# A change to a kernel

A Trainium2 kernel in raw Bass for eight cores. Each change is traced through the code before it is run; then its result is given, and at the end why.

## The inputs

From the reference program:

~~~python
kernel_name = 'mk_sandwich_d1_jaxref_1024_6b115f'
def setup_inputs(seed: int = 0):
    np.random.seed(seed)
    _w = jnp.asarray
    def _L0_attn_setup():
        import jax, jax.numpy as jnp
        import numpy as np
        N_HEADS = 16
        key = jax.random.key(seed)
        k_x, k_q, k_k, k_v, k_o = jax.random.split(key, 5)
        N, S, D = (8, 4096, 1024)
        scale = 0.02
        return {'x': jax.random.normal(k_x, (N, S, D), dtype=jnp.float32), 'Wq': jax.random.normal(k_q, (D, D), dtype=jnp.float32) * scale, 'Wk': jax.random.normal(k_k, (D, D), dtype=jnp.float32) * scale, 'Wv': jax.random.normal(k_v, (D, D), dtype=jnp.float32) * scale, 'Wo': jax.random.normal(k_o, (D, D), dtype=jnp.float32) * scale, 'bo': jnp.zeros((D,), dtype=jnp.float32)}
    _L0_attn_in = _L0_attn_setup()
    def _L0_ffn_setup():
        import jax, jax.numpy as jnp
        import numpy as np
        from jax import lax
        T, B, I, M, O = (256, 64, 1024, 1024, 1024)
        def _xavier(key, shape):
            fan_out, fan_in = shape
            limit = float(np.sqrt(6.0 / (fan_in + fan_out)))
            return jax.random.uniform(key, shape, jnp.float32, -limit, limit)
        key = jax.random.key(seed)
        ks = jax.random.split(key, 9)
        x = jax.random.normal(ks[0], (T, B, I), jnp.float32)
        return {'x': x, 'wf': _xavier(ks[1], (M, I)), 'uf': _xavier(ks[2], (M, M)), 'bf': jnp.zeros((M,), jnp.float32), 'wi': _xavier(ks[3], (M, I)), 'ui': _xavier(ks[4], (M, M)), 'bi': jnp.zeros((M,), jnp.float32), 'wc': _xavier(ks[5], (M, I)), 'uc': _xavier(ks[6], (M, M)), 'bc': jnp.zeros((M,), jnp.float32), 'wo': _xavier(ks[7], (O, I)), 'uo': _xavier(ks[8], (O, M)), 'bo': jnp.zeros((O,), jnp.float32), 'in_c': jnp.zeros((M,), jnp.float32)}
    _L0_ffn_in = _L0_ffn_setup()
    _d = {
        "L0_attn_x": _L0_attn_in["x"],
        "L0_attn_Wq": _L0_attn_in["Wq"],
        "L0_attn_Wk": _L0_attn_in["Wk"],
        "L0_attn_Wv": _L0_attn_in["Wv"],
        "L0_attn_Wo": _L0_attn_in["Wo"],
        "L0_attn_bo": _L0_attn_in["bo"],
        "L0_ffn_wf": _L0_ffn_in["wf"],
        "L0_ffn_uf": _L0_ffn_in["uf"],
        "L0_ffn_bf": _L0_ffn_in["bf"],
        "L0_ffn_wi": _L0_ffn_in["wi"],
        "L0_ffn_ui": _L0_ffn_in["ui"],
        "L0_ffn_bi": _L0_ffn_in["bi"],
        "L0_ffn_wc": _L0_ffn_in["wc"],
        "L0_ffn_uc": _L0_ffn_in["uc"],
        "L0_ffn_bc": _L0_ffn_in["bc"],
        "L0_ffn_wo": _L0_ffn_in["wo"],
        "L0_ffn_uo": _L0_ffn_in["uo"],
        "L0_ffn_bo": _L0_ffn_in["bo"],
        "L0_ffn_in_c": _L0_ffn_in["in_c"],
    }
    _x0 = _d["L0_attn_x"]
    _d["L0_attn_x"] = jax.random.normal(jax.random.fold_in(jax.random.key(seed), 1), (8, 4096, 1024), dtype=_x0.dtype)
    del _x0
    return _d
~~~

## The kernel

This version passes the check below. Parts that the changes do not touch are left out, as marked.

~~~python
import numpy as np
import ml_dtypes
import concourse.bass as bass
import concourse.mybir as mybir
from concourse.bass_utils import run_bass_kernel_spmd
F32 = mybir.dt.float32
BF16 = mybir.dt.bfloat16
AF = mybir.ActivationFunctionType
AL = mybir.AluOpType
AX = mybir.AxisListType.X
D = 1024
NB = 8
NT = 4
NCORES = 8
EPS = 1e-5
NG = 128
FW = ("wf", "uf", "wi", "ui", "wc", "uc", "wo2", "uo2")
def head_groups():
    return ([("V", 0, i % 4, i // 4) for i in range(8)]
            + [("K", 0, i // 2, i % 2) for i in range(8)]
            + [("Q", 0, i // 2, i % 2) for i in range(8)])
def fill(n, i):
    if n == NB - 1:
        return ("F", 0, i // 3, i % 3)
    if n == NB - 2:
        if i < 8:
            return ("V", n + 1, i // 2, i % 2)
        return ("K" if i < 16 else "Q", n + 1, i % 4, i // 4 % 2)
    tt, j = i // 6, i % 6
    if j < 2:
        return ("V", n + 1, tt, j)
    return ("KQ"[tt % 2], n + 1, j - 2, tt // 2)
def slot_groups(G):
    if G >= NG:
        return {128: [("Z", 7, 2, 0), ("Z", 7, 2, 1)],
                130: [("Z", 7, 3, 0), ("Z", 7, 3, 1)]}.get(G, [])
    n, s = G // 16, G % 16
    zt, zh = s // 4, s % 4
    first = zt * 6 + (0, 1, 2, 4)[zh]
    out = [fill(n, i) for i in range(first, first + (1 if zh < 2 else 2))]
    if zh < 2 and (zt >= 2 or n > 0):
        out.append(("Z", n - 1, 2 + zt, zh) if zt < 2 else ("Z", n, zt - 2, zh))
    if n == 6 and s in MV_SLOTS:
        out.append(("M", 0, MV_SLOTS[s], 0))
    return out
MV_SLOTS = {8: 1, 11: 0, 13: 2}
F0_SLOT = {}
for _s in range(16):
    for _k in [k for k in slot_groups(112 + _s) if k[0] == "F" and k[3] == 2]:
        F0_SLOT[_k[2]] = _s
BIG = head_groups() + [k for G in range(NG + 3) for k in slot_groups(G)]
BN = {k: b for b, k in enumerate(BIG)}
ACT_CNT = []
DVE_CNT = []
for _k in BIG:
    ACT_CNT.append((ACT_CNT[-1] if ACT_CNT else 0) + (_k[0] in "VKQF"))
    DVE_CNT.append((DVE_CNT[-1] if DVE_CNT else 0) + (_k[0] in "KQZM"))
def hpos(hq):
    if hq < 16:
        return (hq // 4) * 4 + (hq + 2) % 4
    return hq
def hq_xw(v, half):
    return 4 * v + half if v < 4 else 16 + 2 * (v - 4) + half
def hq_cu(tt, half):
    return 4 * tt + 2 + half
def build():
    nc = bass.Bass("TRN2", target_bir_lowering=False)
    def din(name, shape, dt=F32):
        return nc.dram_tensor(name, shape, dt, kind="ExternalInput").ap()
    def dscr(name, shape, dt):
        return nc.dram_tensor(name, shape, dt, kind="Internal").ap()
# ... lines 72 to 81 left out
    out_d = nc.dram_tensor("out", [32, 128, D], F32, kind="ExternalOutput").ap()
# ... lines 83 to 88 left out
    BASE = 16512
    pos = [BASE]
    def region(size):
        o = pos[0]
        pos[0] += size
        assert pos[0] <= 229368
        return o
    def at(name, shape, dt, off):
        return nc.alloc_sbuf_tensor_at(name, shape, dt, offset=off)
    oWQ, oWK, oWV, oWO = (region(16384) for _ in range(4))
    oQ0, oQ1, oK0, oK1 = (region(16384) for _ in range(4))
    oXZ = region(16384)
    oXLN = region(4096)
    oXT = region(16384)
    oVT = region(16384)
    oP = region(12288)
    oBO = region(4096)
    oXR = region(8192)
    oM = region(1728)
    oEXL = region(2048)
    wq, wk, wv, wo = (at(n, [128, 8192], BF16, o) for n, o in
                      (("wq", oWQ), ("wk", oWK), ("wv", oWV), ("wo", oWO)))
    qst = [at(f"qst{i}", [128, 8192], BF16, o) for i, o in enumerate((oQ0, oQ1))]
    kst = [at(f"kst{i}", [128, 8192], BF16, o) for i, o in enumerate((oK0, oK1))]
    xin = [at(f"xin{i}", [128, D], F32, oXZ + 4096 * i) for i in range(2)]
    zb = [at(f"zb{i}", [128, D], F32, oXZ + 8192 + 4096 * i) for i in range(2)]
    xln = [at(f"xln{i}", [128, D], BF16, oXLN + 2048 * i) for i in range(2)]
    xT = [at(f"xT{i}", [128, 4096], BF16, oXT + 8192 * i) for i in range(2)]
    vtok = [at(f"vtok{i}", [128, D], BF16, oVT + 2048 * i) for i in range(2)]
    vst = [at(f"vst{i}", [128, 16, 128], BF16, oVT + 4096 + 4096 * i) for i in range(3)]
    vhead = [at(f"vhead{i}", [128, D], BF16, oP + 2048 * i) for i in range(4)]
    xhead = [xin[0], xin[1], zb[0], zb[1]]
    p32 = [at(f"p32_{i}", [128, 512], F32, oP + 2048 * i) for i in range(2)]
    pn = [at(f"pn{i}", [128, 512], BF16, oP + 4096 + 1024 * i) for i in range(2)]
    pt = [at(f"pt{i}", [128, 512], BF16, oP + 6144 + 1024 * i) for i in range(2)]
    zT = [at(f"zT{i}", [128, D], BF16, oP + 8192 + 2048 * i) for i in range(2)]
    bo_bc = at("bo_bc", [128, D], F32, oBO)
    ez = at("ez", [128, D], F32, oXR)
    exr = at("exr", [128, D], F32, oXR + 4096)
    exl = at("exl", [128, D], BF16, oEXL)
    xrb = [at(f"xrb{i}", [128, D], F32, oP + 4096 * i) for i in range(2)]
    xln2 = [at(f"xln2_{i}", [128, D], BF16, oP + 8192 + 2048 * i) for i in range(2)]
    xl = ([at(f"xl{i}", [128, D], BF16, oXZ + 2048 * i) for i in range(4)]
          + [xln[0], xln[1], vtok[0], vtok[1]])
    mo = [oM]
    def misc(name, shape, dt):
        n = shape[1] * (4 if dt is F32 else 2)
        o = mo[0]
        mo[0] += (n + 31) // 32 * 32
        assert mo[0] <= oM + 1728
        return at(name, shape, dt, o)
    ident = misc("ident_sb", [128, 128], BF16)
    bvec = [misc(f"bvec{i}", [128, 8], F32) for i in range(4)]
# ... lines 142 to 161 left out
    hmv, hrs, hnm = ([at(f"{nm_}{i}", [128, w], F32, oHM + 96 * j + 32 * i) for i in range(3)]
                     for j, (nm_, w) in enumerate((("hmv", 4), ("hrs", 2), ("hnm", 2))))
    fwt = [at(n, [128, 8192], BF16, o) for n, o in
           zip(FW[:7], (oWV, oK0, oWK, oQ1, oWQ, oK1, oWO))]
    ust = {0: at("ustf", [128, 8192], BF16, oWV), 1: at("usti", [128, 8192], BF16, oWV),
           2: at("ustc", [128, 8192], BF16, oWK)}
    uo2 = [at(f"uo2_{i}", [128, 4096], BF16, o) for i, o in enumerate((oVT + 8192, oP))]
    gat = [[at(f"{n}{i}", [128, 512], F32, o) for n, o in zip(("tf", "ti", "tg"), offs)]
           for i, offs in enumerate(((oXZ, oXZ + 2048, oXZ + 4096), (oXZ + 6144, oXLN, oXLN + 2048)))]
    cst = at("cst", [128, 4096], F32, oQ0)
    cbf = [at("cbf0", [128, 4096], BF16, oVT), at("cbf1", [128, 4096], BF16, oXR)]
    cu = [at(f"cu{i}", [128, D], F32, oQ0 + 4096 * i) for i in range(4)]
    hbuf = [at(f"hbuf{i}", [128, D], F32, o) for i, o in
            enumerate((oXZ, oXZ + 4096, oXLN, oXZ + 8192, oXZ + 12288, oP + 8192))]
    h1 = [at(f"h1_{i}", [128, D], F32, (oK0, oQ1, oK1)[i // 4] + 4096 * (i % 4))
          for i in range(12)]
    hx = {5: at("hx5", [128, 4096], BF16, oWV), 4: at("hx4", [128, 4096], BF16, oWV + 8192),
# ... lines 179 to 181 left out
    def ps(name):
        return nc.alloc_psum_tensor(name, [128, 512], F32)
# ... lines 184 to 186 left out
    psT = nc.alloc_psum_tensor("ps_t", [128, 1024], BF16)
    fbank = [psS[0], psS[1], big[(len(BIG) - 3) % 3], big[(len(BIG) - 2) % 3]]
    hbank = fbank + [psO[0], psO[1]]
    def sem(name):
        return nc.alloc_semaphore(name)
    d_x = [sem(f"d_x{i}") for i in range(2)]
    d_c = sem("d_c")
    d_xh = [sem(f"d_xh{i}") for i in range(4)]
    d_vh = sem("d_vh")
    d_id, d_b = sem("d_id"), sem("d_b")
    d_w = {k: sem(f"d_w{k}") for k in ("V0", "V1", "K0", "K1", "Q0", "Q1", "Z")}
    d_vs = [sem(f"d_vs{i}") for i in range(2)]
    d_vl = [sem(f"d_vl{i}") for i in range(3)]
    d_zs = [sem(f"d_zs{i}") for i in range(2)]
# ... lines 201 to 210 left out
    d_ho = [sem(f"d_ho{i}") for i in range(12)]
    s_ms, s_cst = sem("s_ms"), sem("s_cst")
    s_bs, s_bn, s_rs, s_ap = sem("s_bs"), sem("s_bn"), sem("s_rs"), sem("s_ap")
    s_t1, s_t1e = sem("s_t1"), sem("s_t1e")
    s_big, e_act, e_dve = sem("s_big"), sem("e_act"), sem("e_dve")
# ... lines 216 to 225 left out
    ZLAST = {u: BN[("Z", u // 4, u % 4, 1)] for u in range(32)}
    def tensor(t):
        def group(key):
            kind, n, i, half = key
            b = BN[key]
            bank = big[b % 3]
            if b >= 3:
                if BIG[b - 3][0] in "VKQF":
                    t.wait_ge(e_act, ACT_CNT[b - 3])
                if BIG[b - 3][0] in "KQZM":
                    t.wait_ge(e_dve, DVE_CNT[b - 3])
            if kind == "V":
                if half == 0:
                    t.wait_ge(s_t1e, n * 4 + i + 1)
                if n == 0 and i == 0:
                    t.wait_ge(d_w[f"V{half}"], 16)
                for ft in range(8):
                    mm = t.matmul(bank[:], xT[n % 2][:, ft * 512 + i * 128:ft * 512 + (i + 1) * 128],
                                  wv[:, ft * D + half * 512:ft * D + half * 512 + 512],
                                  start=ft == 0, stop=ft == 7)
            elif kind in "KQ":
                w = wk if kind == "K" else wq
                if i == 0:
                    t.wait_ge(s_t1e, n * 4 + 2 * half + 2)
                if n == 0 and half == 0 and i % 2 == 0:
                    t.wait_ge(d_w[f"{kind}{i // 2}"], 16)
                for e in range(2):
                    c = 2 * i + e
                    for ft in range(8):
                        mm = t.matmul(bank[:, e * 256:(e + 1) * 256],
                                      w[:, ft * D + c * 128:ft * D + (c + 1) * 128],
                                      xT[n % 2][:, ft * 512 + half * 256:ft * 512 + half * 256 + 256],
                                      start=ft == 0, stop=ft == 7)
            elif kind == "F":
                if i == 0:
                    t.wait_ge(d_fw[2 * half], 16)
                    t.wait_ge(p_t2e, 4)
                for ft in range(8):
                    mm = t.matmul(bank[:], fwt[2 * half][:, ft * D + i * 128:ft * D + (i + 1) * 128],
                                  xT[0][:, ft * 512:(ft + 1) * 512], start=ft == 0, stop=ft == 7)
            elif kind == "M":
                t.wait_ge(d_us[i], 16)
                t.wait_ge(s_cst, 1)
                for mt in range(8):
                    for m2 in range(8):
                        mm = t.matmul(bank[:, mt:mt + 1],
                                      ust[i][:, m2 * D + mt * 128:m2 * D + (mt + 1) * 128],
                                      c0b[:, m2:m2 + 1], start=m2 == 0, stop=m2 == 7)
            else:
                u = n * 4 + i
                if half == 0:
                    t.wait_ge(s_oe, 2 * u + 2)
                    if u == 0:
                        t.wait_ge(d_w["Z"], 16)
                for ft in range(8):
                    mm = t.matmul(bank[:], zT[u % 2][:, ft * 128:(ft + 1) * 128],
                                  wo[:, ft * D + half * 512:ft * D + half * 512 + 512],
                                  start=ft == 0, stop=ft == 7)
            mm.then_inc(s_big, 1)
# ... lines 285 to 303 left out
        def values(G):
# ... lines 305 to 311 left out
            for e in range(2):
                a = 2 * uu + e
                for par in range(2):
                    mm = t.matmul(psO[k % 2][:, (a % 4) * 128:(a % 4 + 1) * 128],
                                  vst[u % 3][:, par * 8 + a, :],
                                  pt[G % 2][:, (par * 2 + e) * 128:(par * 2 + e + 1) * 128],
                                  start=par == 0, stop=par == 1)
            mm.then_inc(s_pv, 1)
        def flip1(u):
            t.wait_ge(s_ap, u + 1)
            if u >= 1:
                t.wait_ge(s_t1e, u)
            if u == 0:
                t.wait_ge(d_id, 16)
            for ft in range(8):
                mm = t.transpose(psT[:, ft * 128:(ft + 1) * 128],
                                 xln[u % 2][:, ft * 128:(ft + 1) * 128], ident[:])
            mm.then_inc(s_t1, 1)
        def flip2(u):
            if u < 8:
                t.wait_ge(d_xl[u // 4], 64)
                src = xl[u]
            else:
                t.wait_ge(p_ap, u + 1)
                src = xln2[u % 2]
            if u == 0:
                t.wait_ge(s_t1e, 32)
            else:
                t.wait_ge(p_t2e, u)
            for ft in range(8):
                mm = t.transpose(psT[:, ft * 128:(ft + 1) * 128],
                                 src[:, ft * 128:(ft + 1) * 128], ident[:])
            mm.then_inc(p_t2, 1)
        for u in range(4):
            flip1(u)
        for i, key in enumerate(head_groups()):
            group(key)
            if i in (12, 14, 17, 19):
                flip1(4 + (12, 14, 17, 19).index(i))
        def w_part(n, k):
            q = (n - 1) * 24 + k
            mt, gi = k // 3, k % 3
            if q < 2:
                t.wait_ge(s_exp, NG - 1 + q)
            elif q < 4:
                t.wait_ge(e_dve, DVE_CNT[len(BIG) - 5 + q])
            else:
                t.wait_ge(g_ev, q - 3)
            if k == 0:
                t.wait_ge(p_t2e, 4 * n + 4)
            for ft in range(8):
                t.matmul(fbank[q % 4][:],
                         fwt[2 * gi][:, ft * D + mt * 128:ft * D + (mt + 1) * 128],
                         xT[n % 2][:, ft * 512:(ft + 1) * 512], start=ft == 0, stop=False)
        def u_part(n, k):
            q = (n - 1) * 24 + k
            mt, gi = k // 3, k % 3
            if q < 3:
                t.wait_ge(d_fw[2 * gi + 1], 16)
            for m2 in range(8):
                if k == 0:
                    t.wait_ge(s_cb, 8 * (n - 1) + m2 + 1)
                mm = t.matmul(fbank[q % 4][:],
                              fwt[2 * gi + 1][:, m2 * D + mt * 128:m2 * D + (mt + 1) * 128],
                              cbf[n % 2][:, m2 * 512:(m2 + 1) * 512], start=False, stop=m2 == 7)
            mm.then_inc(s_f, 1)
        for G in range(NG):
# ... lines 379 to 382 left out
            scores(G)
            for key in gs[1:]:
                group(key)
            if G >= 3:
                values(G - 3)
            if n < 6 and s % 4 == 3:
                flip1((n + 2) * 4 + s // 4)
            if n == 6 and s in (2, 5, 8, 11):
                flip2((2, 5, 8, 11).index(s))
            if n == 7 and s in (0, 2, 4, 6):
                flip2(4 + s // 2)
# ... lines 394 to 414 left out
        def h_free(hq):
            if hq < 4:
                t.wait_ge(g_ev, 165 + hq)
            elif hq >= 6:
                t.wait_ge(h_ev, hpos(hq - 6) + 1)
# ... lines 420 to 451 left out
    def vector(v):
        def stats1a(u):
            r = u % 2
            xi = xhead[u % 4] if u < 8 else xin[r]
            if u < 8:
                v.wait_ge(d_xh[u % 4], 16 * (u // 4 + 1))
            else:
                v.wait_ge(d_x[r], 16 * (u // 2 - 3))
            v.bn_stats(bst[r][:, 0:6], xi[:, 0:512])
        def stats1b(u):
            r = u % 2
            xi = xhead[u % 4] if u < 8 else xin[r]
            v.bn_stats(bst[r][:, 6:12], xi[:, 512:1024]).then_inc(s_bs, 1)
            v.wait_ge(s_bs, u + 1)
            v.bn_aggr(mv[r][:], bst[r][:]).then_inc(s_bn, 1)
        def stats1(u):
            stats1a(u)
            stats1b(u)
        def apply1(u):
            r = u % 2
            v.wait_ge(s_rs, u + 1)
            if u >= 2:
                v.wait_ge(s_t1, u - 1)
            xi = xhead[u % 4] if u < 8 else xin[r]
            v.tensor_scalar(xln[r][:], xi[:], mv[r][:, 0:1], rs_[r][:],
                            AL.subtract, AL.mult).then_inc(s_ap, 1)
        def flip1_out(u):
            n, tt = u // 4, u % 4
            v.wait_ge(s_t1, u + 1)
            dst = xT[n % 2][:].rearrange("p (f t) -> p f t", f=8)[:, :, tt * 128:(tt + 1) * 128]
            v.tensor_copy(dst, psT[:].rearrange("p (f t) -> p f t", f=8)).then_inc(s_t1e, 1)
        def evict(key):
            kind, n, i, half = key
            b = BN[key]
            bank = big[b % 3]
            if kind in "VF":
                return
            v.wait_ge(s_big, b + 1)
            if kind == "M":
                if i < 2:
                    v.scalar_tensor_tensor(b0[i][:], bank[:, 0:8], 0.5, hb[i][:],
                                           AL.mult, AL.add).then_inc(e_dve, 1)
                else:
                    v.tensor_tensor(b0[2][:], bank[:, 0:8], bvec[2][:], AL.add).then_inc(e_dve, 1)
                return
            if kind == "Z":
                u = n * 4 + i
                if half == 0 and u >= 2:
                    v.wait_ge(d_zs[u % 2], 16 * (u // 2))
                if u == 0:
                    v.wait_ge(d_b, 16 * 5)
                c = slice(half * 512, half * 512 + 512)
                v.tensor_tensor(zb[u % 2][:, c], bank[:], bo_bc[:, c],
                                AL.add).then_inc(e_dve, 1)
            else:
                st = kst if kind == "K" else qst
                dst = st[n % 2][0:64, :].rearrange("p (t h) -> p t h", h=16)[
                    :, half * 256:(half + 1) * 256, 8 + 2 * i:10 + 2 * i]
                src = bank[64:128, :].rearrange("p (c t) -> p t c", c=2)
                if kind == "K":
                    v.tensor_copy(dst, src).then_inc(e_dve, 1)
                else:
                    v.tensor_scalar(dst, src, 0.125, None, AL.mult).then_inc(e_dve, 1)
        def recip(G):
            v.wait_ge(s_exp, G + 1)
            v.reciprocal(rl[G % 2][:], ls[G % 2][:]).then_inc(s_rc, 1)
        def rowmax(G):
            v.wait_ge(s_s, G + 1)
            v.reduce_max(nm[G % 2][:], psS[G % 2][:].rearrange("p (k c) -> p k c", k=4),
                         axis=AX, negate=True).then_inc(s_rm, 1)
        def ptrans(G):
            v.wait_ge(s_nrm, G + 1)
            if G >= 2:
                v.wait_ge(s_pv, G - 1)
            v.transpose(pt[G % 2][:], pn[G % 2][:]).then_inc(s_tr, 1)
        def post_stats_a(u):
            r = u % 2
            z = ez if u < 8 else zb[r]
            if u < 8:
                v.wait_ge(d_ez, 16 * (u + 1))
            else:
                v.wait_ge(d_lz[r], 32 * (u // 2 - 3))
            v.bn_stats(bst1[r][:, 0:6], z[:, 0:512])
        def post_stats_b(u):
            r = u % 2
            z = ez if u < 8 else zb[r]
            v.bn_stats(bst1[r][:, 6:12], z[:, 512:1024]).then_inc(p_bs1, 1)
            v.wait_ge(p_bs1, u + 1)
            v.bn_aggr(mv1[r][:], bst1[r][:]).then_inc(p_bn1, 1)
        def post_stats(u):
            post_stats_a(u)
            post_stats_b(u)
        def post_x1(u):
            r = u % 2
            v.wait_ge(p_n1, u + 1)
            v.tensor_tensor(xrb[r][:], xrb[r][:], zb[r][:], AL.add).then_inc(p_x1, 1)
        def post_stats2_a(u):
            r = u % 2
            x1 = exr if u < 8 else xrb[r]
            v.wait_ge(p_x1, u + 1)
            v.bn_stats(bst2[r][:, 0:6], x1[:, 0:512])
        def post_stats2_b(u):
            r = u % 2
            x1 = exr if u < 8 else xrb[r]
            v.bn_stats(bst2[r][:, 6:12], x1[:, 512:1024]).then_inc(p_bs2, 1)
            v.wait_ge(p_bs2, u + 1)
            v.bn_aggr(mv2[r][:], bst2[r][:]).then_inc(p_bn2, 1)
        def post_stats2(u):
            post_stats2_a(u)
            post_stats2_b(u)
# ... lines 562 to 574 left out
        def flip2_out(u):
            n, tt = u // 4, u % 4
            v.wait_ge(p_t2, u + 1)
            if tt == 0 and n >= 2:
                v.wait_ge(d_xs[n % 2], 16 * (n // 2))
            dst = xT[n % 2][:].rearrange("p (f t) -> p f t", f=8)[:, :, tt * 128:(tt + 1) * 128]
            v.tensor_copy(dst, psT[:].rearrange("p (f t) -> p f t", f=8)).then_inc(p_t2e, 1)
        def cell(n, mt):
            i = n * 8 + mt
            tf, ti, tg = (x[:] for x in gat[i % 2])
            S_ = cst[:, mt * 512:(mt + 1) * 512]
            if n == 0:
                v.wait_ge(e_act, ACT_CNT[BN[("F", 0, mt, 0)]])
                v.tensor_scalar(tf, tf, 1.0, c02[:, mt:mt + 1],
                                AL.add, AL.mult).then_inc(s_A, 1)
                v.wait_ge(e_act, ACT_CNT[BN[("F", 0, mt, 2)]])
            else:
                v.wait_ge(g_ev, 3 * (i - 8) + 1)
                v.scalar_tensor_tensor(tf, tf, 1.0, S_, AL.add, AL.mult).then_inc(s_A, 1)
                v.wait_ge(g_ev, 3 * (i - 8) + 3)
            v.scalar_tensor_tensor(ti, ti, 1.0, tg, AL.add, AL.mult).then_inc(s_B, 1)
            v.wait_ge(s_A, i + 1)
            v.wait_ge(s_B, i + 1)
            v.scalar_tensor_tensor(S_, tf, 0.5, ti, AL.mult, AL.add).then_inc(s_S, 1)
            if i == 0:
                v.wait_ge(d_ex1, 16 * 8)
                v.wait_ge(d_exl, 16 * 8)
            v.wait_ge(s_S, i + 1)
            v.tensor_scalar(cbf[(n + 1) % 2][:, mt * 512:(mt + 1) * 512], S_, 0.5, None,
                            AL.mult).then_inc(s_cb, 1)
        stats1(0)
        for u in range(4):
            if u < 3:
                stats1(u + 1)
            apply1(u)
            if u >= 1:
                flip1_out(u - 1)
        flip1_out(3)
        for i, key in enumerate(head_groups()):
            evict(key)
            if i in (9, 11, 13, 15):
                stats1(4 + (i - 9) // 2)
                apply1(4 + (i - 9) // 2)
            if i in (12, 14, 17, 19):
                flip1_out(4 + (12, 14, 17, 19).index(i))
        v.wait_ge(d_b, 16 * 5)
        v.tensor_scalar(hb[0][:], bvec[0][:], 0.5, None, AL.mult)
        v.tensor_scalar(hb[1][:], bvec[1][:], 0.5, None, AL.mult)
        v.tensor_copy(c0b[:], bvec[3][:])
        v.tensor_scalar(c02[:], bvec[3][:], 2.0, None, AL.mult).then_inc(s_cst, 1)
        for G in range(NG + 3):
            n, s = G // 16, G % 16
            gs = slot_groups(G)
            if 1 <= G <= NG:
                recip(G - 1)
            if len(gs) > 0:
                evict(gs[0])
            if G < NG:
                rowmax(G)
            if 2 <= G <= NG + 1:
                ptrans(G - 2)
            if G % 4 == 0 and 4 <= G <= 96:
                flip1_out(G // 4 + 7)
            for key in gs[1:]:
                evict(key)
            if n < 6:
                u = G // 4 + 8
                if s % 4 == 0:
                    stats1a(u)
                elif s % 4 == 1:
                    stats1b(u)
                elif s % 4 == 2:
                    apply1(u)
            if 32 <= G <= 96:
                e = (G - 32) // 8
# ... lines 650 to 683 left out
        def h_add(w):
            for half in range(2):
                hq = hq_xw(w, half)
                c = slice(half * 512, half * 512 + 512)
                v.wait_ge(s_h, hq + 1)
                if half == 0 and w >= 6:
                    v.wait_ge(h_po, w - 5)
                v.tensor_tensor(hbuf[w % 6][:, c], hbank[hq % 6][:], cu[w % 4][:, c],
                                AL.add).then_inc(h_ev, 1)
        def h_stats(w):
            r = w % 2
            v.wait_ge(h_th, w + 1)
            if r == 0 and w >= 6:
                v.wait_ge(h_mn, w // 2 - 2)
            v.bn_stats(bst[r][:, 0:6], hbuf[w % 6][:, 0:512])
            v.bn_stats(bst[r][:, 6:12], hbuf[w % 6][:, 512:1024]).then_inc(h_bs, 1)
            v.wait_ge(h_bs, w + 1)
            v.bn_aggr(hmv[w // 2 % 3][:, 2 * r:2 * r + 2], bst[r][:]).then_inc(h_bn, 1)
# ... lines 702 to 715 left out
        h_stats(31)
    def scalar(a):
        def evict(key):
            kind, n, i, half = key
            b = BN[key]
            bank = big[b % 3]
            if kind in "ZM":
                return
            a.wait_ge(s_big, b + 1)
            if kind == "F":
                if i == 0:
                    a.wait_ge(e_dve, DVE_CNT[BN[("M", 0, half, 0)]])
                    a.wait_ge(p_t2, 4)
                elif i == 1:
                    a.wait_ge(p_t2, 6)
                else:
                    a.wait_ge(s_S, i - 1)
                a.activation(gat[i % 2][half][:], bank[:], AF.Tanh, bias=b0[half][:, i:i + 1],
                             scale=0.5 if half < 2 else 1.0).then_inc(e_act, 1)
                return
            if kind == "V":
                u = n * 4 + i
                if half == 0 and u >= 6:
                    a.wait_ge(d_vs[u % 2], 16 * (u // 2 - 2))
                vt = vhead[u] if u < 4 else vtok[u % 2]
                a.copy(vt[:, half * 512:half * 512 + 512], bank[:]).then_inc(e_act, 1)
            else:
                st = kst if kind == "K" else qst
                dst = st[n % 2][0:64, :].rearrange("p (t h) -> p t h", h=16)[
                    :, half * 256:(half + 1) * 256, 2 * i:2 * i + 2]
                a.activation(dst, bank[0:64, :].rearrange("p (c t) -> p t c", c=2), AF.Copy,
                             scale=1.0 if kind == "K" else 0.125).then_inc(e_act, 1)
        def exps(G):
            a.wait_ge(s_rm, G + 1)
            if G == 0:
                a.wait_ge(d_vh, 16 * 4)
            if G >= 2:
                a.wait_ge(s_nrm, G - 1)
            for pk in range(4):
                c = slice(pk * 128, (pk + 1) * 128)
                ex = a.activation(p32[G % 2][:, c], psS[G % 2][:, c], AF.Exp,
                                  bias=nm[G % 2][:, pk:pk + 1],
                                  accum_out=ls[G % 2][:, pk:pk + 1])
            ex.then_inc(s_exp, 1)
        def oevict(k):
            u, half = k // 2, k % 2
            a.wait_ge(s_pv, 2 * k + 2)
            if half == 0 and u >= 2:
                a.wait_ge(s_big, ZLAST[u - 2] + 1)
            dst = zT[u % 2][:].rearrange("p (t a q) -> p a t q", t=8, a=8)[:, half * 4:half * 4 + 4]
            a.copy(dst, psO[k % 2][:].rearrange("p (a t q) -> p a t q", a=4, t=8)).then_inc(s_oe, 1)
        def post_norm(u):
            r = u % 2
            z = ez if u < 8 else zb[r]
            a.wait_ge(p_m1, u + 1)
            a.activation(z[:], z[:], AF.Identity, bias=nmr1[r][:],
                         scale=rs1[r][:]).then_inc(p_n1, 1)
        a.wait_ge(s_mh, 1)
        a.activation(junk[:], mhalf[:, 0:1], AF.Exp)
        for key in head_groups():
            evict(key)
        for G in range(NG + 3):
            n, s = G // 16, G % 16
            gs = slot_groups(G)
            if len(gs) > 0:
                evict(gs[0])
            if G < NG:
                exps(G)
            for key in gs[1:]:
                evict(key)
            if 32 <= G < 96 and G % 8 == 4:
                post_norm((G - 32) // 8)
# ... lines 788 to 806 left out
        def h_apply(w):
            pr, r = w // 2 % 3, w % 2
            a.wait_ge(h_mn, w // 2 + 1)
            a.activation(hbuf[w % 6][:], hbuf[w % 6][:], AF.Identity, bias=hnm[pr][:, r:r + 1],
                         scale=hrs[pr][:, r:r + 1]).then_inc(h_ap, 1)
        for w in range(32):
            a.wait_ge(h_ev, hpos(hq_xw(w, 1)) + 1)
            a.activation(hbuf[w % 6][:], hbuf[w % 6][:], AF.Tanh).then_inc(h_th, 1)
            if w >= 3:
                h_apply(w - 3)
        for w in range(29, 32):
            h_apply(w)
    def gpsimd(g):
        for kind, dst, src in (("V", wv, wv_d), ("K", wk, wk_d), ("Q", wq, wq_d)):
            for c in range(2):
                g.dma_start(out=dst[:].rearrange("p (f m) -> p f m", f=8)[:, :, c * 512:c * 512 + 512],
                            in_=src.rearrange("(f p) m -> p f m", p=128)[:, :, c * 512:c * 512 + 512]
                            ).then_inc(d_w[f"{kind}{c}"], 16)
        g.dma_start(out=wo[:].rearrange("p (f m) -> p f m", f=8),
                    in_=wo_d.rearrange("(f p) m -> p f m", p=128)).then_inc(d_w["Z"], 16)
        g.memset(mhalf[:], -0.5).then_inc(s_mh, 1)
        g.wait_ge(s_mh, 1)
        for i in range(3):
            mem = g.memset(vst[i][:], 0.0)
        mem.then_inc(s_ms, 1)
        def rstd1(u):
            r = u % 2
            g.wait_ge(s_bn, u + 1)
            if u >= 2:
                g.wait_ge(s_ap, u - 1)
            g.tensor_scalar(rs_[r][:], mv[r][:, 1:2], EPS, None, AL.add).then_inc(s_ve, 1)
            g.wait_ge(s_ve, u + 1)
            g.tensor_tensor(rs_[r][:], rs_[r][:], mhalf[:, 0:1], AL.pow).then_inc(s_rs, 1)
        def normp(G):
            g.wait_ge(s_rc, G + 1)
            if G >= 2:
                g.wait_ge(s_tr, G - 1)
            for pk in range(4):
                c = slice(pk * 128, (pk + 1) * 128)
                op = g.tensor_scalar(pn[G % 2][:, c], p32[G % 2][:, c], rl[G % 2][:, pk:pk + 1],
                                     1.0, AL.mult, AL.mult)
            op.then_inc(s_nrm, 1)
        def post_r1(u):
            r = u % 2
            g.wait_ge(p_bn1, u + 1)
            g.tensor_scalar(rs1[r][:], mv1[r][:, 1:2], EPS, None, AL.add).then_inc(p_ve1, 1)
            g.wait_ge(p_ve1, u + 1)
            g.tensor_tensor(rs1[r][:], rs1[r][:], mhalf[:, 0:1], AL.pow).then_inc(p_r1, 1)
            g.wait_ge(p_r1, u + 1)
            g.tensor_scalar(nmr1[r][:], mv1[r][:, 0:1], rs1[r][:], -1.0,
                            AL.mult, AL.mult).then_inc(p_m1, 1)
        def post_r2(u):
            r = u % 2
            g.wait_ge(p_bn2, u + 1)
            g.tensor_scalar(rs2[r][:], mv2[r][:, 1:2], EPS, None, AL.add).then_inc(p_ve2, 1)
            g.wait_ge(p_ve2, u + 1)
            g.tensor_tensor(rs2[r][:], rs2[r][:], mhalf[:, 0:1], AL.pow).then_inc(p_r2, 1)
        def precast(i):
            w, q = i // 4, i % 4
            g.dma_start(out=fw_scr[w].rearrange("p (f m) -> p f m", f=8)[:, 2 * q:2 * q + 2, :],
                        in_=fw_d[w].rearrange("(f p) m -> p f m", p=128)[:, 2 * q:2 * q + 2, :]
                        ).then_inc(d_pre[w], 16)
        for u in range(8):
            rstd1(u)
        for G in range(NG + 3):
            n, s = G // 16, G % 16
            if 1 <= G <= NG:
                normp(G - 1)
            if n < 6 and s % 4 == 2:
                rstd1((n + 2) * 4 + s // 4)
            if 32 <= G <= 96:
                e = (G - 32) // 8
                if G % 8 == 4:
                    post_r1(e)
                elif G % 8 == 5:
                    g.wait_ge(p_n1, e + 1)
                    g.wait_ge(d_exr, 16 * (e + 1))
                    g.tensor_tensor(exr[:], exr[:], ez[:], AL.add).then_inc(p_x1, 1)
                elif G % 8 == 0 and e > 0:
                    post_r2(e - 1)
            if G < 96 and G % 3 == 1:
                precast(G // 3)
        for u in range(8, 32):
            post_r1(u)
            post_r2(u)
        def h_rstd(p):
            m = hmv[p % 3][:].rearrange("p (t c) -> p c t", c=2)
            g.wait_ge(h_bn, 2 * p + 2)
            if p >= 3:
                g.wait_ge(h_ap, 2 * (p - 3) + 2)
            g.tensor_scalar(hrs[p % 3][:], m[:, 1, :], EPS, None, AL.add).then_inc(h_ve, 1)
            g.wait_ge(h_ve, p + 1)
            g.tensor_tensor(hrs[p % 3][:], hrs[p % 3][:], mhalf[:], AL.pow).then_inc(h_r, 1)
            g.wait_ge(h_r, p + 1)
            g.tensor_tensor(hnm[p % 3][:], m[:, 0, :], hrs[p % 3][:], AL.mult).then_inc(h_m, 1)
            g.wait_ge(h_m, p + 1)
            g.tensor_scalar(hnm[p % 3][:], hnm[p % 3][:], -1.0, None, AL.mult).then_inc(h_mn, 1)
        def h_out(w):
            g.wait_ge(h_ap, w + 1)
            g.wait_ge(d_h1[w % 12], 16 * (w // 12 + 1))
            g.tensor_tensor(h1[w % 12][:], h1[w % 12][:], hbuf[w % 6][:], AL.add).then_inc(h_po, 1)
        for w in range(36):
            if w % 2 == 0 and 2 <= w <= 32:
                h_rstd(w // 2 - 1)
            if w >= 4:
                h_out(w - 4)
    def sync(s):
        def xload(u):
            s.wait_ge(s_ap, u - 1)
            s.dma_start(out=xin[u % 2][:], in_=x_d[u]).then_inc(d_x[u % 2], 16)
        def xload_head(u):
            if u >= 4:
                s.wait_ge(s_ap, u - 3)
            s.dma_start(out=xhead[u % 4][:], in_=x_d[u]).then_inc(d_xh[u % 4], 16)
        def vstore(u):
            s.wait_ge(e_act, ACT_CNT[BN[("V", u // 4, u % 4, 1)]])
            if u < 4:
                s.dma_start(out=v_scr[u], in_=vhead[u][:]).then_inc(d_vh, 16)
            else:
                s.dma_start(out=v_scr[u], in_=vtok[u % 2][:]).then_inc(d_vs[u % 2], 16)
        def vload(u):
            if u < 4:
                s.wait_ge(d_vh, 16 * 4)
            else:
                s.wait_ge(d_vs[u % 2], 16 * (u // 2 - 1))
            if u < 3:
                s.wait_ge(s_ms, 1)
            else:
                s.wait_ge(s_pv, 4 * (u - 3) + 4)
            for par in range(2):
                src = bass.AP(tensor=v_scr.tensor, offset=u * 131072 + par * 65536,
                              ap=[[64, 128], [8192, 8], [1, 64]])
                s.dma_start(out=vst[u % 3][:, par * 8:par * 8 + 8, par * 64:par * 64 + 64],
                            in_=src).then_inc(d_vl[u % 3], 16)
        def zstore(u):
            s.wait_ge(e_dve, DVE_CNT[ZLAST[u]])
            s.dma_start(out=z_scr[u], in_=zb[u % 2][:]).then_inc(d_zs[u % 2], 16)
        def fload(w):
            s.wait_ge(d_pre[w], 64)
            s.dma_start(out=fwt[w][:], in_=fw_scr[w]).then_inc(d_fw[w], 16)
        def early_z_load(u):
            s.wait_ge(d_zs[u % 2], 16 * (u // 2 + 1))
            if u >= 1:
                s.wait_ge(p_x1, u)
            s.dma_start(out=ez[:], in_=z_scr[u]).then_inc(d_ez, 16)
        def early_xr_load(u):
            if u >= 1:
                s.wait_ge(d_ex1, 16 * u)
                s.wait_ge(p_ap, u)
            s.dma_start(out=exr[:], in_=xr_d[u]).then_inc(d_exr, 16)
        def early_x1_store(u):
            s.wait_ge(p_x1, u + 1)
            s.dma_start(out=x1_scr[u], in_=exr[:]).then_inc(d_ex1, 16)
        def early_xl_store(u):
            s.wait_ge(p_ap, u + 1)
            s.dma_start(out=xl_scr[u], in_=exl[:]).then_inc(d_exl, 16)
        def xl_load(u):
            s.wait_ge(d_exl, 16 * (4 if u < 4 else 8))
            s.dma_start(out=xl[u][:], in_=xl_scr[u]).then_inc(d_xl[u // 4], 16)
        def u_stage(i):
            s.wait_ge(d_pre[2 * i + 1], 64)
            s.dma_start(out=ust[i][:], in_=fw_scr[2 * i + 1]).then_inc(d_us[i], 16)
# ... lines 969 to 971 left out
                s.wait_ge(d_zs[r], 16 * 16)
            else:
                s.wait_ge(p_x1, u - 1)
            s.dma_start(out=zb[r][:], in_=z_scr[u]).then_inc(d_lz[r], 16)
            if u < 10:
                s.wait_ge(s_pv, NG)
            else:
                s.wait_ge(d_x1[r], 16 * (u // 2 - 4))
                s.wait_ge(p_ap, u - 1)
            s.dma_start(out=xrb[r][:], in_=xr_d[u]).then_inc(d_lz[r], 16)
        def post_store(u):
            s.wait_ge(p_x1, u + 1)
            s.dma_start(out=x1_scr[u], in_=xrb[u % 2][:]).then_inc(d_x1[u % 2], 16)
        def xs_store(n):
            s.wait_ge(p_t2e, 4 * n + 4)
            s.dma_start(out=xs_scr[n], in_=xT[n % 2][:]).then_inc(d_xs[n % 2], 16)
        s.dma_start(out=ident[:], in_=id_d).then_inc(d_id, 16)
        for u in range(8):
            xload_head(u)
        for i in range(2):
            s.dma_start(out=qst[i][64:72, :], in_=mq_d).then_inc(d_c, 16)
            s.dma_start(out=kst[i][64:72, :], in_=mk_d).then_inc(d_c, 16)
        for u in range(4):
            vstore(u)
        for u in range(3):
            vload(u)
        for i in range(4):
            s.dma_start(out=bvec[i][:], in_=bias_d[i]).then_inc(d_b, 16)
        s.dma_start(out=bo_bc[:], in_=bass.AP(tensor=bo_d.tensor, offset=0,
                                              ap=[[0, 128], [1, D]])).then_inc(d_b, 16)
        for u in range(8, 10):
            xload(u)
        for G in range(NG + 3):
            n, sl = G // 16, G % 16
            if (G + 5) % 4 == 0 and 3 <= (G + 5) // 4 < 32:
                vload((G + 5) // 4)
            if 30 <= G <= 97:
                e = (G - 32) // 8
                if G % 8 == 6:
                    if e >= 0:
                        early_x1_store(e)
                    if e < 7:
                        early_z_load(e + 1)
                elif G % 8 == 1:
                    if e > 0:
                        early_xl_store(e - 1)
                    if e < 8:
                        early_xr_load(e)
            if n < 6 and sl % 4 == 1:
                vstore((n + 1) * 4 + sl // 4)
            elif n == 6 and sl in (1, 2, 3, 5):
                vstore(28 + (1, 2, 3, 5).index(sl))
            for key in slot_groups(G):
                if key[0] == "Z" and key[3] == 1:
                    zstore(key[1] * 4 + key[2])
            if n < 6 and sl % 4 == 2 and G // 4 + 10 < 32:
                xload(G // 4 + 10)
            if n == 6:
                if sl == 0:
                    s.wait_ge(s_ap, 32)
                    for u in range(4):
                        xl_load(u)
                elif sl == 6:
                    s.wait_ge(s_big, BN[("V", 7, 3, 1)] + 1)
                    u_stage(1)
                elif sl == 7:
                    s.wait_ge(s_t1, 32)
                    s.wait_ge(d_vs[0], 16 * 14)
                    s.wait_ge(d_vs[1], 16 * 14)
                    for u in range(4, 8):
                        xl_load(u)
                elif sl == 9:
                    s.wait_ge(s_big, BN[("M", 0, 1, 0)] + 1)
                    u_stage(0)
                elif sl == 11:
                    s.wait_ge(s_big, BN[("K", 7, 3, 1)] + 1)
                    u_stage(2)
                elif sl == 12:
                    s.wait_ge(s_big, BN[("M", 0, 0, 0)] + 1)
                    fload(0)
                elif sl == 14:
                    s.wait_ge(s_big, BN[("M", 0, 2, 0)] + 1)
                    fload(2)
            elif n == 7:
                if sl == 0:
                    s.wait_ge(s_big, BN[("Q", 7, 3, 1)] + 1)
                    fload(4)
                    s.wait_ge(s_s, 112)
                    fload(1)
                elif sl == 1:
                    xs_store(0)
                elif sl == 9:
                    xs_store(1)
                elif sl == 15:
                    s.wait_ge(s_s, NG)
                    fload(3)
# ... lines 1068 to 1086 left out
        def h1_load(w):
            n, tt = 7 - w // 4, w % 4
            if w >= 12:
                s.wait_ge(d_ho[w % 12], 16 * (w // 12))
            else:
                s.wait_ge(d_x1[(n * 4 + tt) % 2], 16 * 12)
            s.dma_start(out=h1[w % 12][:], in_=x1_scr[n * 4 + tt]).then_inc(d_h1[w % 12], 16)
        def hx_load(n):
            s.wait_ge(d_xs[n % 2], 16 * 3)
            s.dma_start(out=hx[n][:], in_=xs_scr[n]).then_inc(d_hx[n], 16)
# ... lines 1097 to 1116 left out
    with nc.allow_low_precision("bf16 matmul operands and attention weights; "
                                "fp32 accumulation, state and layer norms"):
        with nc.Block() as block:
# ... lines 1120 to 1123 left out
            block.sync(sync)
    return nc
_CACHE = {}
HEADS = np.concatenate([np.arange(0, 16, 2), np.arange(1, 16, 2)])
def _rows_for_core(j):
    tt, a, q = np.meshgrid(np.arange(4), np.arange(8), HEADS, indexing="ij")
    return (256 * q + 32 * j + 8 * tt + a).reshape(-1)
def kernel(L0_attn_x, L0_attn_Wq, L0_attn_Wk, L0_attn_Wv, L0_attn_Wo,
           L0_attn_bo, L0_ffn_wf, L0_ffn_uf, L0_ffn_bf, L0_ffn_wi, L0_ffn_ui,
# ... lines 1133 to 1136 left out
    TT = lambda a: np.ascontiguousarray(np.asarray(a, f32).T)
# ... lines 1138 to 1164 left out
    for j in range(NCORES):
        out[:, _rows_for_core(j), :] = res.results[j]["out"].reshape(NB, 512, D)
    return out
~~~

## The check

Each version is built for the chip and then run in the instruction-level simulator with its race detector on. The run must end, and the outputs must be finite and agree with the reference within bounds. A version can fail by a data race, a semaphore race, a deadlock, NaN or inf, wrong values, a read of memory that it has not written, or a refusal by the build. The simulator fills memory that was never written with NaN and refuses most reads of bytes that still belong to an earlier tile. The race detector takes semaphore waits and drains, with what follows from them, as order. Queue order serves between TensorE's matmuls and transposes, except in the row-tile case below; on another engine it does not order a compute instruction's write after an earlier compute instruction's read, whatever the distance. It also counts as data races, when nothing orders them, two engines on one PSUM bank and 32-partition quadrant, reads included; two matmuls from different row tiles of one tiling mode into one bank and quadrant; and two Pool instructions in which different Q7 cores both read or both write the same 16 partitions, the cores being counted from each operand's start partition. A wait on an engine's compute instruction covers its earlier compute instructions. Most reads of SBUF or PSUM bytes last written under another tensor's name are refused, padding included.

## Change 1, to the kernel above

~~~diff
--- before.py
+++ after.py
@@ -16,7 +16,7 @@
 NG = 128
 FW = ("wf", "uf", "wi", "ui", "wc", "uc", "wo2", "uo2")
 def head_groups():
-    return ([("V", 0, i % 4, i // 4) for i in range(8)]
+    return ([("V", i // 4 % 2, i % 4, i // 8) for i in range(16)]
             + [("K", 0, i // 2, i % 2) for i in range(8)]
             + [("Q", 0, i // 2, i % 2) for i in range(8)])
 def fill(n, i):
@@ -36,8 +36,11 @@
                 130: [("Z", 7, 3, 0), ("Z", 7, 3, 1)]}.get(G, [])
     n, s = G // 16, G % 16
     zt, zh = s // 4, s % 4
-    first = zt * 6 + (0, 1, 2, 4)[zh]
-    out = [fill(n, i) for i in range(first, first + (1 if zh < 2 else 2))]
+    if n == 0:
+        out = [("KQ"[zt % 2], 1, zh, zt // 2)]
+    else:
+        first = zt * 6 + (0, 1, 2, 4)[zh]
+        out = [fill(n, i) for i in range(first, first + (1 if zh < 2 else 2))]
     if zh < 2 and (zt >= 2 or n > 0):
         out.append(("Z", n - 1, 2 + zt, zh) if zt < 2 else ("Z", n, zt - 2, zh))
     if n == 6 and s in MV_SLOTS:
@@ -116,7 +119,8 @@
     xT = [at(f"xT{i}", [128, 4096], BF16, oXT + 8192 * i) for i in range(2)]
     vtok = [at(f"vtok{i}", [128, D], BF16, oVT + 2048 * i) for i in range(2)]
     vst = [at(f"vst{i}", [128, 16, 128], BF16, oVT + 4096 + 4096 * i) for i in range(3)]
-    vhead = [at(f"vhead{i}", [128, D], BF16, oP + 2048 * i) for i in range(4)]
+    vhead = [at(f"vhead{i}", [128, D], BF16, (oP, oK1)[i // 4] + 2048 * (i % 4))
+             for i in range(8)]
     xhead = [xin[0], xin[1], zb[0], zb[1]]
     p32 = [at(f"p32_{i}", [128, 512], F32, oP + 2048 * i) for i in range(2)]
     pn = [at(f"pn{i}", [128, 512], BF16, oP + 4096 + 1024 * i) for i in range(2)]
@@ -342,12 +346,11 @@
                 mm = t.transpose(psT[:, ft * 128:(ft + 1) * 128],
                                  src[:, ft * 128:(ft + 1) * 128], ident[:])
             mm.then_inc(p_t2, 1)
-        for u in range(4):
-            flip1(u)
+        flip1(0)
         for i, key in enumerate(head_groups()):
+            if i < 7:
+                flip1(i + 1)
             group(key)
-            if i in (12, 14, 17, 19):
-                flip1(4 + (12, 14, 17, 19).index(i))
         def w_part(n, k):
             q = (n - 1) * 24 + k
             mt, gi = k // 3, k % 3
@@ -504,6 +507,8 @@
                 v.tensor_tensor(zb[u % 2][:, c], bank[:], bo_bc[:, c],
                                 AL.add).then_inc(e_dve, 1)
             else:
+                if kind == "K" and n == 1 and i == 0 and half == 0:
+                    v.wait_ge(d_vh, 16 * 8)
                 st = kst if kind == "K" else qst
                 dst = st[n % 2][0:64, :].rearrange("p (t h) -> p t h", h=16)[
                     :, half * 256:(half + 1) * 256, 8 + 2 * i:10 + 2 * i]
@@ -603,25 +608,20 @@
             v.tensor_scalar(cbf[(n + 1) % 2][:, mt * 512:(mt + 1) * 512], S_, 0.5, None,
                             AL.mult).then_inc(s_cb, 1)
         stats1(0)
-        for u in range(4):
-            if u < 3:
+        for u in range(8):
+            if u < 7:
                 stats1(u + 1)
             apply1(u)
             if u >= 1:
                 flip1_out(u - 1)
-        flip1_out(3)
-        for i, key in enumerate(head_groups()):
-            evict(key)
-            if i in (9, 11, 13, 15):
-                stats1(4 + (i - 9) // 2)
-                apply1(4 + (i - 9) // 2)
-            if i in (12, 14, 17, 19):
-                flip1_out(4 + (12, 14, 17, 19).index(i))
+        flip1_out(7)
         v.wait_ge(d_b, 16 * 5)
         v.tensor_scalar(hb[0][:], bvec[0][:], 0.5, None, AL.mult)
         v.tensor_scalar(hb[1][:], bvec[1][:], 0.5, None, AL.mult)
         v.tensor_copy(c0b[:], bvec[3][:])
         v.tensor_scalar(c02[:], bvec[3][:], 2.0, None, AL.mult).then_inc(s_cst, 1)
+        for key in head_groups():
+            evict(key)
         for G in range(NG + 3):
             n, s = G // 16, G % 16
             gs = slot_groups(G)
@@ -735,11 +735,13 @@
                 return
             if kind == "V":
                 u = n * 4 + i
-                if half == 0 and u >= 6:
-                    a.wait_ge(d_vs[u % 2], 16 * (u // 2 - 2))
-                vt = vhead[u] if u < 4 else vtok[u % 2]
+                if half == 0 and u >= 10:
+                    a.wait_ge(d_vs[u % 2], 16 * (u // 2 - 4))
+                vt = vhead[u] if u < 8 else vtok[u % 2]
                 a.copy(vt[:, half * 512:half * 512 + 512], bank[:]).then_inc(e_act, 1)
             else:
+                if kind == "K" and n == 1 and i == 0 and half == 0:
+                    a.wait_ge(d_vh, 16 * 8)
                 st = kst if kind == "K" else qst
                 dst = st[n % 2][0:64, :].rearrange("p (t h) -> p t h", h=16)[
                     :, half * 256:(half + 1) * 256, 2 * i:2 * i + 2]
@@ -747,8 +749,6 @@
                              scale=1.0 if kind == "K" else 0.125).then_inc(e_act, 1)
         def exps(G):
             a.wait_ge(s_rm, G + 1)
-            if G == 0:
-                a.wait_ge(d_vh, 16 * 4)
             if G >= 2:
                 a.wait_ge(s_nrm, G - 1)
             for pk in range(4):
@@ -826,9 +826,6 @@
                     in_=wo_d.rearrange("(f p) m -> p f m", p=128)).then_inc(d_w["Z"], 16)
         g.memset(mhalf[:], -0.5).then_inc(s_mh, 1)
         g.wait_ge(s_mh, 1)
-        for i in range(3):
-            mem = g.memset(vst[i][:], 0.0)
-        mem.then_inc(s_ms, 1)
         def rstd1(u):
             r = u % 2
             g.wait_ge(s_bn, u + 1)
@@ -868,6 +865,9 @@
                         ).then_inc(d_pre[w], 16)
         for u in range(8):
             rstd1(u)
+        for i in range(3):
+            mem = g.memset(vst[i][:], 0.0)
+        mem.then_inc(s_ms, 1)
         for G in range(NG + 3):
             n, s = G // 16, G % 16
             if 1 <= G <= NG:
@@ -920,15 +920,15 @@
             s.dma_start(out=xhead[u % 4][:], in_=x_d[u]).then_inc(d_xh[u % 4], 16)
         def vstore(u):
             s.wait_ge(e_act, ACT_CNT[BN[("V", u // 4, u % 4, 1)]])
-            if u < 4:
+            if u < 8:
                 s.dma_start(out=v_scr[u], in_=vhead[u][:]).then_inc(d_vh, 16)
             else:
                 s.dma_start(out=v_scr[u], in_=vtok[u % 2][:]).then_inc(d_vs[u % 2], 16)
         def vload(u):
-            if u < 4:
-                s.wait_ge(d_vh, 16 * 4)
-            else:
-                s.wait_ge(d_vs[u % 2], 16 * (u // 2 - 1))
+            if u < 8:
+                s.wait_ge(d_vh, 16 * 8)
+            else:
+                s.wait_ge(d_vs[u % 2], 16 * (u // 2 - 3))
             if u < 3:
                 s.wait_ge(s_ms, 1)
             else:
@@ -991,14 +991,14 @@
         for i in range(2):
             s.dma_start(out=qst[i][64:72, :], in_=mq_d).then_inc(d_c, 16)
             s.dma_start(out=kst[i][64:72, :], in_=mk_d).then_inc(d_c, 16)
-        for u in range(4):
-            vstore(u)
-        for u in range(3):
-            vload(u)
         for i in range(4):
             s.dma_start(out=bvec[i][:], in_=bias_d[i]).then_inc(d_b, 16)
         s.dma_start(out=bo_bc[:], in_=bass.AP(tensor=bo_d.tensor, offset=0,
                                               ap=[[0, 128], [1, D]])).then_inc(d_b, 16)
+        for u in range(8):
+            vstore(u)
+        for u in range(3):
+            vload(u)
         for u in range(8, 10):
             xload(u)
         for G in range(NG + 3):
@@ -1017,7 +1017,7 @@
                         early_xl_store(e - 1)
                     if e < 8:
                         early_xr_load(e)
-            if n < 6 and sl % 4 == 1:
+            if 0 < n < 6 and sl % 4 == 1:
                 vstore((n + 1) * 4 + sl // 4)
             elif n == 6 and sl in (1, 2, 3, 5):
                 vstore(28 + (1, 2, 3, 5).index(sl))
@@ -1036,8 +1036,8 @@
                     u_stage(1)
                 elif sl == 7:
                     s.wait_ge(s_t1, 32)
-                    s.wait_ge(d_vs[0], 16 * 14)
-                    s.wait_ge(d_vs[1], 16 * 14)
+                    s.wait_ge(d_vs[0], 16 * 12)
+                    s.wait_ge(d_vs[1], 16 * 12)
                     for u in range(4, 8):
                         xl_load(u)
                 elif sl == 9:
~~~

### Trace

1. Diff in order.
- `head_groups`: V covers sequences 0 and 1 (16 groups), then K and Q of 0.
- `slot_groups`: block n=0 now holds one K or Q group of sequence 1 per slot, plus Z as before.
- `vhead`: grows from 4 to 8 tiles, the last four at `oK1`.
- PE head: `flip1(0)`, then `flip1(i + 1)` before group i for i<7.
- DVE and ACT `evict`: a `d_vh >= 128` wait at K(1,0,0).
- DVE head: all eight stats/apply/flip come first, the bias constants before the evictions.
- ACT V eviction: `vhead` for u<8, d_vs thresholds lowered by two stores.
- `exps`: the `d_vh` wait goes away.
- Pool: the vst memsets follow `rstd1(0..7)`.
- Sync: `vstore`/`vload` thresholds, bias loads before the V stores, no V store in block 0, and 14 becomes 12.

2. Group order and counts. Head V keys by index: 0-3 are V(0,0..3) half 0, 4-7 are V(1,0..3) half 0, 8-11 are V(0,·) half 1 and 12-15 are V(1,·) half 1. All 16 are unique. Block 0: zt=0 gives K(1,0..3,0), zt=1 gives Q half 0, zt=2 K half 1, zt=3 Q half 1. That is 16 distinct keys and nothing lost. The head grows by 8 and block 0 shrinks by 8, so `len(BIG)` is unchanged and the `fbank` residues mod 3 hold. V half 1 of (0,0) still waits `d_w["V1"]`.

3. Does the interleaved head deadlock? `flip1(1)` needs s_ap 2 and s_t1e 1. DVE runs stats1(0); u=0: stats1(1), apply1(0); u=1: stats1(2), apply1(1), flip1_out(0). apply1(2) needs s_t1 1, given by flip1(0). apply1(3) needs s_t1 2, given by flip1(1), whose s_t1e 1 comes from flip1_out(0) in the earlier trip. Middle: group 4 is V(1,0,0) and needs s_t1e 5; flip1(5) just before it needs the same 5. Group 3 reuses bank 0 and waits ACT_CNT[0]=1, an ACT copy that waits only on s_big. Last: apply1(7) needs s_t1 6, from flip1(5); flip1_out(7) needs s_t1 8, from flip1(7) before group 6. `xload_head(7)` needs s_ap 4, met before stats1(7). No cycle appears.

4. Does DVE's early `d_b` wait block? The sync queue issues the five d_b DMAs right after the x and mask loads, before any vstore. The last wait ahead of them is s_ap 4, so 80 is reached.

5. Are the mv and bst reuses ordered? bn_aggr(2) writes mv[0] after apply1(0) read it. `v.wait_ge(s_bs, u + 1)` waits on a bn_stats issued after apply1(0), and a wait covers that engine's earlier instructions. rs_ is covered by `g.wait_ge(s_ap, u - 1)`.

6. The vst memsets. Pool finishes rstd1(7), then signals s_ms. `vload(0..2)` waits d_vh 128 and s_ms 1. rstd1 does not depend on vload, so there is no cycle.

7. d_vs arithmetic. Stores begin at u=8. vload(8): 16*(4-3)=16, the first even store. vload(31): 16*12, the last odd one. ACT at u=10 waits 16 before overwriting vtok[0]; u=31 waits 16*11. There are 12 stores per parity, so the xl guard of 16*12 is right. Sync block 1 starts at vstore(8), and 0-7 go in the head.

8. Old vhead 0-3 against p32. The d_vh wait left `exps`, but slot 0's gs[0] is K(1,0,0). ACT evicts it before exps(0), with `a.wait_ge(d_vh, 16 * 8)`. p32 comes later on ACT; pn, pt and zT follow through s_exp and its successors. Ordered.

9. The new tiles at oK1. `vhead[4]` is [128, 1024] BF16 at bytes oK1+0 to 2047; 5, 6 and 7 follow, up to oK1+8191. `kst[1]` is [128, 8192] BF16 at oK1, 16384 bytes per partition. Its data rows 0-63 are written by K(1) evictions, which wait on d_vh 128; that direction closes. Who else writes kst[1]? Sync: `s.dma_start(out=kst[i][64:72, :], in_=mk_d).then_inc(d_c, 16)`, with i=1, partitions 64-71, all 8192 columns. The ACT copy `a.copy(vt[:, half * 512:half * 512 + 512], bank[:])` writes all 128 partitions, so for u=4 half 0 it writes partitions 64-71, bytes oK1 to oK1+1023. The same bytes are written by DMA and by ACT.

10. Is there an order between these writes? The mask DMA is issued after `xload_head(7)` passed s_ap 4. Its completion is signalled on d_c. The ACT copy for V(1,0) waits only s_big 5, with u=4 below the `u >= 10` branch. That group waits s_t1e 5, which rests on apply1(4), x loads, rstd1 and the earlier flips. None of the printed head code on PE, DVE, Pool or ACT waits on d_c; the use of d_c lies in left-out lines (scores, presumably). The sync bias loads come after the mask in the queue, but ACT does not wait for d_b before the copy. Nothing orders the mask DMA against the ACT write: a write-write race on partitions 64-71. This holds whatever the timings.

11. What follows if the DMA lands first, as is likely? The mask rows of kst[1] for columns 0-4095 then hold V values under the name vhead. The K eviction writes only rows `[0:64, :]`, so they are not restored. The later scores of sequence 1 would read them if they take the mask rows; scores is left out. That would be a refused read or a wrong mask, and comes at block 1, later than the V eviction. If the DMA lands last, the vstore of vhead[4] also reads mask bytes, and that read is itself unordered with the DMA.

12. Other oK1 users: `fwt[5]` and `h1` come far later. xT[1] is read by block 0's K/Q and rewritten by flip1_out(12) at G=20, after them. These close.

13. Weighing. The head pipeline, counts and p32 ordering hold. The first fault met is the unordered pair on kst[1] rows 64-71: sync's mask DMA and ACT's vhead[4] copy, in the head, present on every schedule. The clobbered mask is a second fault, met in block 1. The forecast is a data race.

Verdict before the run: it fails with a data race (chance of passing: 4 in 100).

### Result

The version failed with a data race.

~~~text
RaceCondition: Single-core race (core 0)
WRITE(vhead4_68) without proper synchronization with prior op WRITE(kst1_50) that updates d_c to 64, but this WRITE only waited on d_c >= 0. The prior op is SDMA packets on HWDGE queue of SP (qSPDynamicHW) engines 0,1,2,3,4,5,6,7 (#12 on engine 0).
Prior Instruction I-16571 :  SP DMACopy out=[dt.bfloat16@kst1_50_set+524288:[[8192, 8], [1, 8192]]] in=[dt.bfloat16@maskk_set:[[8192, 8], [1, 8192]]] queue=qSPDynamicHW mode=Copy oob_is_err=True cce_op=AluOpType.bypass single_packet=False ant_dge_precooked=True  update:S[d_c]+=16
Current Instruction I-12909 : ACT TensorCopy out=[dt.bfloat16@vhead4_68_set:[[1024, 128], [1, 512]]] in=[dt.float32@ps_big1_set:[[512, 128], [1, 512]]]  update:S[e_act]++1
~~~

## Trying a fix

Steps 9 and 10 found this fault. The message's WRITE(vhead4_68) is ACT's copy for V(1,0) half 0; WRITE(kst1_50), updating d_c to 64, is the fourth mask DMA, on partitions 64-71. ACT waited on d_c >= 0 only. The mask must land after the stores, which also cures step 11's clobbering.

~~~diff
--- before.py
+++ after.py
@@ -991,5 +991,6 @@
         for i in range(2):
             s.dma_start(out=qst[i][64:72, :], in_=mq_d).then_inc(d_c, 16)
-            s.dma_start(out=kst[i][64:72, :], in_=mk_d).then_inc(d_c, 16)
+            if i == 0:
+                s.dma_start(out=kst[i][64:72, :], in_=mk_d).then_inc(d_c, 16)
         for i in range(4):
             s.dma_start(out=bvec[i][:], in_=bias_d[i]).then_inc(d_b, 16)
@@ -998,4 +999,6 @@
         for u in range(8):
             vstore(u)
+        s.wait_ge(d_vh, 16 * 8)
+        s.dma_start(out=kst[1][64:72, :], in_=mk_d).then_inc(d_c, 16)
         for u in range(3):
             vload(u)
~~~

The wait for d_vh 128 puts the kst[1] mask after every vhead copy and every store's read, and nothing later overwrites rows 64-71 before sequence 1 is scored. d_c still totals 64 in the same order. Its consumer is likely the first scores, after all V groups, so no cycle should form. Rows 72-127 keep V data but were never written before, so they are likely unread. The left-out lines are the main risk. Chance of passing: 84 in 100.

The patched version passed the check.

The pass confirms the repair. Sync's wait for d_vh 128 puts the mask write after the `vhead` copies and stores; the patched version was not run on a chip. It gives up the early `kst[1]` mask load. "The mask must land after the stores" holds only while the tiles stay at `oK1`; moving them off `kst[1]` would also do. That scores consume d_c, and that rows 72-127 go unread, were guesses at left-out lines.

## Why change 1 failed

The deciding rule comes from the Trainium skill's DMA page: a wait on a DMA's completion semaphore, or what follows from such a wait, orders what comes after the DMA's write; ACT had neither here, and nothing else ordered its copy after the mask DMA. The patch orders the pair the other way, by a wait before the mask DMA is issued. The change's `d_vh` waits guard the K evictions, not the mask. Before the change all four `vhead` tiles lay in `oP`, clear of `kst[1]`.

A chip could be harmed: if the mask lands first, V values replace it in columns 0-4095 and the printed evictions restore only rows 0-63 (not run).

The trace in hindsight. Steps 9 and 10 decided it, by asking who else writes `kst[1]` and which wait covers d_c, and their conclusion holds. Recounting gives the same s_big 5, d_vs 12 stores per parity, s_ap 4 and flip1_out(12) at G=20.

Step 11's overwritten mask follows from the printed writes, but its harm in block 1 rested on left-out scores code, as the step said, and was not run. The patched version writes the mask after the V tiles are stored, so it has neither the race nor the overwriting. Its pass also supports the closings on the head pipeline and the d_vs counts.

To carry over. When a staging tile is laid over a buffer that looks idle, list every writer and reader of that buffer on all its partitions, one-time constant loads included, and find what orders each before or after the new write, be it a semaphore wait, an explicit drain or what follows from them; also ask whether the constants must survive.
